# A change to a kernel

A Trainium2 kernel in raw Bass. Each change is traced through the code before it is run; then its result is given, and at the end why.

## The inputs

The reference program's inputs, by name, type and shape:

~~~text
L0_attn_x: float32 [8, 512, 512]
L0_attn_w_qkv: float32 [512, 1536]
L0_attn_w_o: float32 [512, 512]
L0_ffn_ln1_w: float32 [512]
L0_ffn_ln2_w: float32 [512]
L0_ffn_kv_d_w: float32 [512, 128]
L0_ffn_q_d_w: float32 [512, 128]
L0_ffn_k_u_w: float32 [128, 256]
L0_ffn_v_u_w: float32 [128, 512]
L0_ffn_q_u_w: float32 [128, 256]
L0_ffn_rope_k_w: float32 [512, 256]
L0_ffn_rope_q_w: float32 [128, 256]
L0_ffn_o_w: float32 [512, 512]
L0_ffn_sh_gate: float32 [512, 256]
L0_ffn_sh_up: float32 [512, 256]
L0_ffn_sh_down: float32 [256, 512]
L0_ffn_r_gate: float32 [7, 512, 256]
L0_ffn_r_up: float32 [7, 512, 256]
L0_ffn_r_down: float32 [7, 256, 512]
L0_ffn_router_w: float32 [512, 7]
L0_ffn_router_b: float32 [7]
~~~

## The kernel

This version passes the check below. Parts that the changes do not touch are left out, as marked.

~~~python
import collections
import itertools
from contextlib import ExitStack
import numpy as np
import concourse.bass as bass
from concourse import mybir
F32 = mybir.dt.float32
F32R = mybir.dt.float32r
BF16 = mybir.dt.bfloat16
U32 = mybir.dt.uint32
ALU = mybir.AluOpType
ACT = mybir.ActivationFunctionType
P = 128
D = 512
CT = D // P
T = 512
TT = T // P
NH = 16
HD = D // NH
GH = P // HD
NG = NH // GH
RD = HD // 2
LAT = D // 4
FF = 256
FT = FF // P
NR = 7
# ... lines 27 to 32 left out
OUTS = NG + 1
# ... lines 34 to 37 left out
WIDE = CT * FF
CHUNKS = 3 * WIDE // 512
# ... lines 40 to 48 left out
    def bank(self, name):
        return self.tensor[:, self.at(name), :]
    def full(self, name):
        return self.filled, self.number[name] + 1
# ... lines 53 to 137 left out
    if step in ("Y", "LAT"):
# ... lines 139 to 157 left out
    for share, step in core:
# ... lines 159 to 174 left out
    for j, (first, apart) in enumerate(((0.08, 0.03), (0.22, 0.04), (0.42, 0.03), (0.58, 0.03))):
# ... lines 176 to 208 left out
        if step in ("KR", "KU") and which[1] == 0:
            yield step, which[0]
        if step in ("V", "Y", "LAT") and which[2] == 0:
# ... lines 212 to 216 left out
        if step in ("S", "M"):
            yield step, *which
def attention_layers(nc, x, weights, tables, ln1_w, x1_out, xin_kept, h_out, summed, x_slots, blocks):
    w_qkv, w_o, kv_d, q_d, k_u, v_u, q_u, rope_k, rope_q, o_w = weights
    cores = 2 * blocks
    order = list(attention_order(cores))
    with ExitStack() as ctx:
        def sb(name, shape, dt=F32):
            return ctx.enter_context(nc.sbuf_tensor(name, shape, dt))
        def semaphore(name):
            return ctx.enter_context(nc.semaphore(name))
# ... lines 228 to 241 left out
        ones = sb("ones", [P, HD])
        minus_half = sb("minus_half", [P, TT])
        mask = sb("mask", [P, T])
        rows = sb("rows", [P, TT, D])
        normed = sb("normed", [P, TT, D])
        xT = sb("XT", [P, CT, T])
# ... lines 248 to 260 left out
        stats = sb("stats", [P, 3, TT, 6])
# ... lines 262 to 269 left out
        out_ps = ctx.enter_context(nc.psum_tensor("out_ps", [P, 512], F32))
        sum_ps = ctx.enter_context(nc.psum_tensor("sum_ps", [P, 512], F32))
# ... lines 272 to 275 left out
        consts = semaphore("consts")
# ... lines 277 to 282 left out
        stats_done = [semaphore(f"stats_done{n}") for n in range(3)]
# ... lines 284 to 321 left out
        with nc.Block() as block:
# ... lines 323 to 613 left out
            def _(dve):
# ... lines 615 to 662 left out
                def rotate_keys(n):
# ... lines 664 to 666 left out
                    for m in (n, n + 1):
                        if m >= NG:
                            dve.wait_ge(*middle.full(("kT", m - NG)))
                        to = qk[:, m % NG, 1, :, :].rearrange("p t (h s d) -> p t h s d", h=GH, s=2)
# ... lines 671 to 678 left out
                def maxima(n, h, part):
# ... lines 680 to 684 left out
                    for t in ((0, 1), (2,), (3,))[part]:
# ... lines 686 to 690 left out
                        first = P * 2 * (t == 1)
                        width = P * (t + 1)
                        ins = dve.tensor_tensor_reduce(
# ... lines 694 to 753 left out
            def _(pe):
                def tile_of(rows_T, c, t):
                    return rows_T[:, c, t * P:(t + 1) * P]
                def columns(p, k):
                    name = "XT", p, k
                    s, a = core_of(p)
                    pe.wait_ge(*middle.empty(name))
                    if k == 0 and a == 0:
                        pe.wait_ge(first_normed, TT * (s + 1))
                    if k == 0 and a == 1:
                        pe.wait_ge(xr_done, TT * (s + 1))
                    for t in range(TT):
                        ins = pe.transpose(tile_of(middle.tensor, middle.at(name), t), normed[:, t, k * P:(k + 1) * P],
                                           ident[:, :])
                    ins.then_inc(middle.filled, 1)
                def latents(p, m, c):
# ... lines 770 to 772 left out
                    ins = pe.matmul(middle.bank(name), wlat[:, c, m, :], xT[:, c, :], start=(c == 0), stop=(c == CT - 1))
                    if c == CT - 1:
                        ins.then_inc(middle.filled, 1)
                def project(n, which, t):
# ... lines 777 to 785 left out
                    to = tile_of(middle.tensor, middle.at(name), t)
                    if a == 0:
                        first = which * D + g * P
                        for c in range(CT):
                            ins = pe.matmul(to, tile_of(xT, c, t), wqkv[:, c, first:first + P],
                                            start=(c == 0), stop=(c == CT - 1))
                    else:
                        ins = pe.matmul(to, tile_of(latT, 1, t),
# ... lines 794 to 797 left out
                def rotated_keys(n, t):
                    name = "KR", n
                    first = n % NG * GH * RD
# ... lines 801 to 805 left out
                    for c in range(CT):
                        ins = pe.matmul(tile_of(middle.tensor, middle.at(name), t), tile_of(xT, c, t),
# ... lines 808 to 810 left out
                def plain_keys(n, t):
                    name = "KU", n
                    first = n % NG * GH * RD
# ... lines 814 to 817 left out
                    ins = pe.matmul(tile_of(middle.tensor, middle.at(name), t), tile_of(latT, 0, t),
# ... lines 819 to 821 left out
                def transpose_group(n, which):
# ... lines 823 to 827 left out
                    for t in range(TT):
                        ins = pe.transpose(tile_of(middle.tensor, middle.at(name), t), qk[:, n % NG, which, t, :],
                                           ident[:, :])
                    ins.then_inc(middle.filled, 1)
                def values(p, t, c):
# ... lines 833 to 835 left out
                    if core_of(p)[1] == 0:
                        ins = pe.matmul(middle.bank(name), tile_of(xT, c, t), wqkv[:, c, 2 * D:3 * D],
                                        start=(c == 0), stop=(c == CT - 1))
                    else:
                        mine = slice(c * P, (c + 1) * P)
                        ins = pe.matmul(middle.bank(name)[:, mine], tile_of(latT, 0, t), wvu[:, mine],
# ... lines 842 to 844 left out
                def scores(n, h, part):
# ... lines 846 to 850 left out
                    for t in ((0, 1), (2,), (3,))[part]:
                        width = max(2 * P, P * (t + 1))
                        first = 2 * P * (t == 1)
                        ins = pe.matmul(score.bank(name)[:, first:first + width],
# ... lines 855 to 865 left out
                def scores_less_max(n, j, h):
# ... lines 867 to 869 left out
                    first = min(P * j, T - 2 * P)
# ... lines 871 to 875 left out
                def times_v(n, j):
# ... lines 877 to 883 left out
                    for h in range(GH):
                        head = (GH * g + h) * HD
                        ins = pe.matmul(out_ps[h * HD:(h + 1) * HD, P * j:T], v[:, c % 2, j, head:head + HD],
                                        probs[j][:, h, :], start=(j == 0), stop=(j == TT - 1))
                    ins.then_inc(pv_done, 1)
                def sums(n):
                    pe.wait_ge(added, 2 * (n + 1))
                    for j in (0, TT - 1):
                        for h in range(GH):
                            ins = pe.matmul(sum_ps[h * HD:(h + 1) * HD, P * j:T], ones[:, :], probs[j][:, h, :],
                                            start=(j == 0), stop=(j == TT - 1))
                    ins.then_inc(sum_done, 1)
                def output(f, t, c):
# ... lines 897 to 902 left out
                    ins = pe.matmul(middle.bank(name), tile_of(outT, (NG * f + c) % OUTS, t), wo[:, core_of(f)[1], c, :],
# ... lines 904 to 907 left out
                for step, *which in order:
# ... lines 909 to 930 left out
                    if step == "ST":
# ... lines 932 to 937 left out
                        output(*which)
TOP = 2
# ... lines 940 to 957 stand in the diff
                        for kind, n in self.kinds]
        self.unit_of = {o: u for u, o in enumerate(self.opening)}
    def __len__(self):
        return len(self.kinds)
    def weights(self, u):
        kind, n = self.kinds[u]
        return {"early": 0, "routed": n + 1, "late": self.routed + 1}[kind]
    def home(self, o):
        return self.unit_of[o] % 2 if o in self.unit_of else 2
    def closing(self):
        late = list(range(EARLY, self.blocks))
        early = list(range(EARLY))
        order = [s for pair in zip(late, early) for s in pair]
        return order + early[len(late):]
def expert_order(units):
    blocks, routed, sequences = units.blocks, units.routed, units.sequences
    count = len(units)
    closing = units.closing()
    def opening(o, c):
        return [("XT", o, c)]
    def splits(u, first, last):
        if u + 1 < count and units.weights(u + 1) != units.weights(u):
            return [("SW", units.weights(u + 1), k) for k in range(first, last)]
        return []
    def closing_of(m):
# ... lines 983 to 1007 stand in the diff
                yield "LH", u + 1
        yield "GU", u, 0, 0
# ... lines 1010 to 1071 stand in the diff
        more = u + 1 < count
        o = units.opening[u + 1] if more else None
        yield "OUT", u - 1
        if kind == "routed":
# ... lines 1076 to 1083 stand in the diff
            yield "XT", o, 0
        yield from splits(u, 0, 3)
        yield "GU", u, 0, 1
        yield "FA", u, 0
        if more:
            yield "XT", o, 1
        yield "AH", u, 0
        yield from splits(u, 3, 5)
        yield "GU", u, 1, 0
        yield "TA", u, 1
        if more:
            yield "XT", o, 2
        yield from splits(u, 5, 6)
# ... lines 1097 to 1099 left out
        if more:
            yield "XT", o, 3
        if more and units.kinds[u + 1][0] == "routed":
            yield "EX", n + 1
        if late > 0:
# ... lines 1105 to 1115 stand in the diff
    assert blocks == REGION
    routed = (TOP * blocks * T + NR * (T - 1)) // T
    units = Units(blocks, routed)
    order = list(expert_order(units))
    sequences, closing = units.sequences, units.closing()
    NOBODY = blocks * T
    FAR = 2 * blocks * T
    with ExitStack() as ctx:
        def sb(name, shape, dt=F32):
            return ctx.enter_context(nc.sbuf_tensor(name, shape, dt))
        def semaphore(name):
            return ctx.enter_context(nc.semaphore(name))
# ... lines 1128 to 1136 left out
        ahead = sb("ahead", [P, P])
        ones = sb("ones2", [P, P])
# ... lines 1139 to 1141 left out
        hsum = sb("hsum", [P, 2, TT, D])
        xr = sb("xr", [P, XR, TT, ROW])
# ... lines 1144 to 1149 left out
        y = sb("y", [P, GIVEN, TT, D])
# ... lines 1151 to 1154 left out
        where = sb("where", [P, TT, 8], U32)
        wheref = sb("wheref", [P, TT, TOP])
        den = sb("den", [P, TT])
# ... lines 1158 to 1164 stand in the diff
        mine = sb("mine", [P, TOP, TT, NR])
        slotf = sb("slotf", [P, TOP, TT])
        slot = sb("slot", [P, blocks, TOP, TT], U32)
# ... lines 1168 to 1171 left out
        turn = sb("turn", [P, routed])
# ... lines 1173 to 1179 left out
        before = sb("before", [P, routed])
# ... lines 1181 to 1189 left out
        stats = sb("stats2", [P, TT, 6])
# ... lines 1191 to 1196 left out
            return Ring(tensor, semaphore(f"{name}_filled"), [semaphore(f"{name}_freed{k}") for k in range(n)], names)
        kinds = {"XT": "xT", "LG": "z", "ZT": "zT", "RK": "rank"}
        into = ring("into", 2, [(("gate", "up")[n], u, m) for u in range(len(units)) for m in range(FT) for n in range(2)])
# ... lines 1200 to 1206 stand in the diff
        router_high = semaphore("router_high")
        router_low = semaphore("router_low")
        split_high = semaphore("split_high")
        split_low = semaphore("split_low")
        x_in = [semaphore(f"x_in{n}") for n in range(XR)]
# ... lines 1212 to 1218 stand in the diff
        xr_done = semaphore("xr_done2")
        x_high = semaphore("x_high")
        x_low = semaphore("x_low")
# ... lines 1222 to 1225 left out
        routed_done = semaphore("routed_done")
# ... lines 1227 to 1229 left out
        table_done = semaphore("table_done")
        goal_step = semaphore("goal_step")
# ... lines 1232 to 1239 stand in the diff
        close_step = semaphore("close_step")
# ... lines 1241 to 1251 stand in the diff
                return h_added, TT * n + t + 1
            if kind == "routed":
                return y_done, TT * n + t + 1
            return late_added, TT * (n - EARLY) + t + 1
        with nc.Block() as block:
            @block.sync
            def _(sp):
# ... lines 1259 to 1264 left out
                def load_weights(i):
                    if i > 0:
                        sp.wait_ge(split_high, CHUNKS * i)
                        sp.wait_ge(split_low, CHUNKS * i)
# ... lines 1269 to 1278 left out
                def rows_free(o):
                    b = o - XR
                    if b >= 0:
                        sp.wait_ge(*opening.full(("xT", b, CT - 1)))
# ... lines 1283 to 1289 stand in the diff
                    s = sequences[o]
                    rows_free(o)
                    sp.dma_start(xr[:, o % XR, :, 0:D], h_in[s:s + 1, :, :].rearrange(rows, p=P)).then_inc(x_in[o % XR], 16)
                def keep_normed(o):
# ... lines 1294 to 1300 stand in the diff
                    if k == 0:
                        for b in range(blocks):
                            sp.wait_ge(scattered[b], 16 * TOP * TT)
                    if k < routed:
                        place_of = sp.value_load(table[0:1, 1, k:k + 1], min_val=0, max_val=NR * REGION - 1)
                        sp.dma_start(xr[:, o % XR].rearrange("p j c -> p (j c)").unsqueeze(1),
# ... lines 1307 to 1312 stand in the diff
                    if s >= 2:
                        sp.wait_ge(h_kept, 16 * (s - 1))
                    sp.dma_start(hsum[:, s % 2], h_in[s:s + 1, :, :].rearrange(rows, p=P)).then_inc(h_in_done[s % 2], 16)
                def keep_h(s):
                    sp.wait_ge(h_added, TT * (s + 1))
                    if s > 0:
# ... lines 1319 to 1341 stand in the diff
                    if step == "LS":
                        load_small()
                    if step == "LW":
# ... lines 1345 to 1347 left out
                    if step == "LR":
                        load_tile(blocks + which[0])
                    if step == "XT" and which[1] == CT - 1 and which[0] < blocks and sequences[which[0]] >= EARLY:
# ... lines 1351 to 1362 stand in the diff
                pool.memset(ones[:, :], 1.0).then_inc(consts_step, 1)
                pool.memset(upto[:, :, :], 1.0).then_inc(consts_step, 1)
                pool.memset(minus_half[:, :], -0.5).then_inc(consts, 1)
                pool.wait_ge(consts_step, 3)
                pool.affine_select(out=ident[:, :], in_=ident[:, :], compare_op=ALU.not_equal, fill=1.0,
                                   base=0, pattern=[[-1, P]], channel_multiplier=1).then_inc(consts, 1)
# ... lines 1369 to 1374 stand in the diff
                          allow_small_or_imprecise_dtypes=True).then_inc(consts, 1)
                pool.iota(steps[:, :], pattern=[[T, REGION]], base=0, channel_multiplier=0,
                          allow_small_or_imprecise_dtypes=True).then_inc(consts, 1)
                pool.iota(turn[:, :], pattern=[[1, routed]], base=0, channel_multiplier=0,
                          allow_small_or_imprecise_dtypes=True).then_inc(consts, 1)
                pool.affine_select(out=ahead[:, :], in_=ones[:, :], compare_op=ALU.is_ge, fill=0.0,
                                   base=-1, pattern=[[1, P]], channel_multiplier=-1).then_inc(consts, 1)
                pool.affine_select(out=upto[:, :, :], in_=upto[:, :, :], compare_op=ALU.is_ge, fill=0.0,
                                   base=0, pattern=[[1, NR], [-1, NR]], channel_multiplier=0).then_inc(consts, 1)
                pool.iota(offset[:, :], pattern=[[REGION * T, NR]], base=0, channel_multiplier=0,
                          allow_small_or_imprecise_dtypes=True).then_inc(consts, 1)
                pool.iota(token[:, :], pattern=[[P, TT]], base=-FAR, channel_multiplier=1,
                          allow_small_or_imprecise_dtypes=True).then_inc(consts, 1)
                pool.iota(nobody[:, :], pattern=[[0, 1]], base=NOBODY, channel_multiplier=1,
                          allow_small_or_imprecise_dtypes=True).then_inc(consts, 1)
                def row_scale(o):
                    pool.wait_ge(squared, TT * (o + 1))
# ... lines 1392 to 1398 left out
                def scatter(o):
                    pool.wait_ge(placed, o + 1)
                    for j in range(TOP):
                        for t in range(TT):
                            pool.indirect_dma_start(
                                out=flat_slots, out_offset=bass.IndirectOffsetOnAxis(ap=slot[:, o, j, t:t + 1], axis=0),
                                in_=xr[:, o % XR, t, :], in_offset=None).then_inc(scattered[o], 16)
# ... lines 1406 to 1446 left out
            def _(act):
# ... lines 1448 to 1477 left out
                def logits(o):
                    act.wait_ge(*opening.full(("z", o)))
                    act.activation(zT[0:NR, :], opening.bank(("z", o))[0:NR, :], ACT.Identity, bias=rb[:, 0:1])\
                       .then_inc(opening.release(("z", o)), 1)
                def chances(o):
                    act.wait_ge(*opening.full(("zT", o)))
                    if o > 0:
                        act.wait_ge(routed_done, o)
# ... lines 1486 to 1488 left out
                def take_y(u):
                    k = units.kinds[u][1]
                    if k >= GIVEN:
                        act.wait_ge(*given(k - GIVEN))
                    act.wait_ge(goal_done, k + 1)
                    for t in range(TT):
                        act.wait_ge(*down.full((u, t)))
                        act.activation(y[:, k % GIVEN, t, :], down.bank((u, t)), ACT.Copy, scale=gain[:, k % XR, t:t + 1])\
                           .then_inc(y_done, 1)
                def tanh(u, m):
                    act.wait_ge(*into.full(("gate", u, m)))
                    if u > 0:
                        act.wait_ge(act_low, (u - 1) * FT + m + 1)
                    act.activation(acts[:, m, :], into.bank(("gate", u, m)), ACT.Tanh, scale=0.5).then_inc(tanh_done, 1)
                def high_acts(u, m):
                    act.wait_ge(*into.out(("up", u, m)))
                    if u > 0:
                        act.wait_ge(*down.full((u - 1, TT - 1)))
                    act.activation(acth[:, m, :], acts[:, m, :], ACT.Copy).then_inc(act_high, 1)
                def close_norm(s):
# ... lines 1509 to 1515 stand in the diff
                for step, *which in order:
                    if step == "WR":
# ... lines 1518 to 1520 left out
                    if step == "NM":
                        normed(*which)
                    if step == "XT":
                        high_rows(*which)
                    if step == "LG":
# ... lines 1526 to 1537 left out
            def _(dve):
                def split(i, k):
                    n, half_of = divmod(k, 2)
                    mine_ = slice(half_of * 512, half_of * 512 + 512)
                    dve.wait_ge(split_high, CHUNKS * i + k + 1)
# ... lines 1543 to 1561 left out
                def routing(o):
                    done = o * ROUTE
                    s = sequences[o]
                    beside = xr[:, o % XR, :, D:ROW]
# ... lines 1566 to 1576 left out
                    dve.tensor_tensor(den[:, :], best[:, :, 0], best[:, :, 1], ALU.add).then_inc(route_step, 1)
# ... lines 1578 to 1584 left out
                    for j in range(TOP):
                        dve.tensor_tensor(chosen[:, j, :, :], number[:, :].unsqueeze(1).to_broadcast([P, TT, NR]),
                                          wheref[:, :, j].unsqueeze(2).to_broadcast([P, TT, NR]), ALU.is_equal)\
                           .then_inc(route_step, 1)
                    dve.tensor_tensor(beside[:, :, 0], best[:, :, 1], rden[:, :], ALU.mult)
                    dve.tensor_tensor(beside[:, :, 1], apart[:, :], rden[:, :], ALU.mult)
                    dve.tensor_copy(beside[:, :, 2], wheref[:, :, 0])
# ... lines 1592 to 1598 stand in the diff
                def placing(o):
                    name = "rank", o
                    done = o * PLACE
                    dve.wait_ge(*opening.full(name))
                    counted = opening.bank(name)
                    dve.tensor_tensor(place[:, :, :], counted[:, 0:TT * NR].rearrange("p (t e) -> p t e", t=TT),
                                      offset[:, :].unsqueeze(1).to_broadcast([P, TT, NR]), ALU.add)\
                       .then_inc(table_step, 1)
                    dve.tensor_tensor(base[:, :], base[:, :], counted[:, TT * NR:(TT + 1) * NR], ALU.add)\
# ... lines 1608 to 1610 left out
                    dve.tensor_tensor(mine[:, :, :, :].rearrange("p j t e -> p j (t e)"),
                                      chosen[:, :, :, :].rearrange("p j t e -> p j (t e)"),
                                      place[:, :, :].rearrange("p t e -> p (t e)").unsqueeze(1)
                                      .to_broadcast([P, TOP, TT * NR]), ALU.mult).then_inc(table_step, 1)
                    dve.wait_ge(*opening.out(name))
                    dve.tensor_tensor(offset[:, :], base[:, :], region[:, :], ALU.add).then_inc(table_step, 1)
                    done += 2
                    dve.wait_ge(table_step, done)
                    dve.tensor_reduce(slotf[:, :, :].rearrange("p j t -> p (j t)"),
                                      mine[:, :, :, :].rearrange("p j t e -> p (j t) e"),
                                      mybir.AxisListType.X, ALU.add).then_inc(table_step, 1)
# ... lines 1622 to 1671 left out
                def goals(k):
                    beside = xr[:, (blocks + k) % XR, :, D:ROW]
# ... lines 1674 to 1678 left out
                    dve.scalar_tensor_tensor(out=gain[:, k % XR, :], in0=beside[:, :, 2], scalar=expert[:, k:k + 1],
                                             in1=beside[:, :, 1], op0=ALU.is_equal, op1=ALU.mult).then_inc(goal_step, 1)
# ... lines 1681 to 1683 left out
                    dve.tensor_tensor(gain[:, k % XR, :], gain[:, k % XR, :], beside[:, :, 0], ALU.add).then_inc(goal_step, 1)
                    dve.wait_ge(goal_step, 3 * k + 3)
                    dve.tensor_copy(goal[:, k % XR, :], goalf[:, :]).then_inc(goal_done, 1)
# ... lines 1687 to 1691 left out
                def full_acts(u, m):
                    dve.wait_ge(*into.out(("gate", u, m)))
                    dve.wait_ge(*into.full(("up", u, m)))
                    dve.scalar_tensor_tensor(out=acts[:, m, :], in0=acts[:, m, :], scalar=1.0 / 16.0,
                                             in1=into.bank(("up", u, m)), op0=ALU.mult, op1=ALU.mult)\
# ... lines 1697 to 1700 left out
                def add_shared(u):
                    s = units.kinds[u][1]
                    dve.wait_ge(h_in_done[s % 2], 16 * (s // 2 + 1))
                    for t in range(TT):
                        dve.wait_ge(*down.full((u, t)))
                        dve.tensor_tensor(hsum[:, s % 2, t, :], down.bank((u, t)), hsum[:, s % 2, t, :], ALU.add)\
# ... lines 1707 to 1725 stand in the diff
                            dve.wait_ge(shift_done, m - 1)
# ... lines 1727 to 1736 stand in the diff
                for step, *which in order:
                    if step == "SQ":
# ... lines 1739 to 1744 left out
                    if step == "XT":
                        low_rows(*which)
                    if step == "ZT":
# ... lines 1748 to 1767 left out
            def _(pe):
                def product(to, pairs, first=True, last=True):
                    for n, (left, right) in enumerate(pairs):
                        ins = pe.matmul(to, left, right, start=(first and n == 0), stop=(last and n == len(pairs) - 1))
# ... lines 1772 to 1775 left out
                def transposed_rows(o, c):
# ... lines 1777 to 1780 left out
                    if c == 0 and o >= blocks:
                        pe.wait_ge(x_in[o % XR], 16 * (o // XR + 1))
                    for t in range(TT):
                        ins = pe.transpose(opening.bank(name)[:, t * P:(t + 1) * P], xr[:, o % XR, t, c * P:(c + 1) * P],
                                           ident[:, :])
                    ins.then_inc(opening.filled, 1)
                def logits(o):
# ... lines 1788 to 1790 left out
                    pe.wait_ge(*opening.out(("xT", o, CT - 1)))
                    pe.wait_ge(*opening.out(("xT", o, CT - 2)))
                    pairs = []
                    for c in range(CT):
                        pairs += three((wrh, xh), (wrl, xl), np.s_[:, c, :], np.s_[:, units.home(o), c, :])
                    product(opening.bank(("z", o))[0:NR, :], pairs).then_inc(opening.filled, 1)
                def logits_by_token(o):
# ... lines 1798 to 1800 left out
                    for t in range(TT):
                        ins = pe.transpose(opening.bank(name)[:, t * P:(t + 1) * P], zT[:, t * P:(t + 1) * P], ident[:, :])
                    ins.then_inc(opening.filled, 1)
                def rank(o):
                    name = "rank", o
# ... lines 1806 to 1817 stand in the diff
                    o = units.opening[u]
                    if m == 0 and n == 0:
                        pe.wait_ge(split_low, CHUNKS * (i + 1))
                        pe.wait_ge(*opening.out(("xT", o, CT - 1)))
                        pe.wait_ge(*opening.out(("xT", o, CT - 2)))
                    name = ("gate", "up")[n], u, m
                    pairs = []
                    for c in range(CT):
                        first = c * FF + m * P
                        pairs += three((wh, xh), (wl, xl), np.s_[:, i % 2, n, first:first + P],
                                       np.s_[:, units.home(o), c, :])
                    pe.wait_ge(*into.empty(name))
                    product(into.bank(name), pairs).then_inc(into.filled, 1)
                def out_of_hidden(u, m):
                    i = units.weights(u)
                    pe.wait_ge(act_low, u * FT + m + 1)
                    for t in range(TT):
                        if m == 0 and u > 0:
                            pe.wait_ge(*evacuated(u - 1, t))
                        ins = product(down.bank((u, t)),
                                      three((acth, wh), (actl, wl), np.s_[:, m, t * P:(t + 1) * P],
                                            np.s_[:, i % 2, 2, m * D:(m + 1) * D]),
                                      first=(m == 0), last=(m == FT - 1))
                        if m == FT - 1:
                            ins.then_inc(down.filled, 1)
                pe.wait_ge(consts, N_POOL)
# ... lines 1844 to 1856 left out
def build(nc, a, out, blocks):
    kept = [nc.dram_tensor(name, (blocks, T, D), F32, kind="Internal").ap() for name in ("x1_kept", "xin_kept", "h_kept")]
    x_slots = nc.dram_tensor("x_slots", (NR * REGION, P, TT * ROW), F32, kind="Internal").ap()
    summed = nc.dram_tensor("h_summed", (blocks * T + P, D), F32, kind="Internal").ap()
    normed = nc.dram_tensor("normed_kept", (blocks - EARLY, T, D), F32, kind="Internal").ap()
# ... lines 1862 to 1875 left out
def kernel(**inputs):
# ... lines 1877 to 1882 left out
    for to, of in (("gates", "gate"), ("ups", "up"), ("downs", "down")):
        shared, routed = np.asarray(inputs.pop(f"L0_ffn_sh_{of}")), np.asarray(inputs.pop(f"L0_ffn_r_{of}"))
# ... lines 1885 to 1893 left out
    blocks = inputs["L0_attn_x"].shape[0]
# ... lines 1895 to 1898 left out
~~~

## The check

Each version is built for the chip and then run in the instruction-level simulator with its race detector on. The run must end, and the outputs must be finite and agree with the reference within bounds. A version can fail by a data race, a semaphore race, a deadlock, NaN or inf, wrong values, a read of memory that it has not written, or a refusal by the build. The simulator fills memory that was never written with NaN and refuses most reads of bytes that still belong to an earlier tile. The race detector takes semaphore waits and drains, with what follows from them, as order. Queue order serves between TensorE's matmuls and transposes, except in the row-tile case below; on another engine it does not order a compute instruction's write after an earlier compute instruction's read, whatever the distance. It also counts as data races, when nothing orders them, two engines on one PSUM bank and 32-partition quadrant, reads included; two matmuls from different row tiles of one tiling mode into one bank and quadrant; and two Pool instructions in which different Q7 cores both read or both write the same 16 partitions, the cores being counted from each operand's start partition. A wait on an engine's compute instruction covers its earlier compute instructions. Most reads of SBUF or PSUM bytes last written under another tensor's name are refused, padding included.

## Change 1, to the kernel above

~~~diff
--- before.py
+++ after.py
@@ -940,18 +940,19 @@
 REGION = 8
 XR = 4
 ROW = D + 4
-EARLY = 5
+EARLY = 4
 GIVEN = 3
+SUMS = 2 + GIVEN
 def opened_sequences(blocks):
-    late = iter(range(EARLY, blocks))
-    order = [0]
-    for s in range(1, EARLY):
-        order += [*itertools.islice(late, 1), s]
-    return order + list(late)
+    late = list(range(EARLY, blocks))
+    beside = [[late[u], u + 1] for u in range(EARLY - 1)]
+    beside[-1][1:1] = late[EARLY - 1:]
+    return beside
 class Units:
     def __init__(self, blocks, routed):
         self.blocks, self.routed = blocks, routed
-        self.sequences = opened_sequences(blocks)
+        self.beside = opened_sequences(blocks)
+        self.sequences = [0] + [s for some in self.beside for s in some]
         self.kinds = [("early", s) for s in range(EARLY)] + [("routed", k) for k in range(routed)] + \
                      [("late", s) for s in range(EARLY, blocks)]
         self.opening = [self.sequences.index(n) if kind == "early" else blocks + n + (routed - EARLY) * (kind == "late")
@@ -983,25 +984,26 @@
         yield "CA", closing[m]
         if m > 0:
             yield "CO", closing[m - 1]
-            if m + 1 < blocks:
-                yield "LB", closing[m + 1]
+            yield "ST", m - 1
+            if m - 1 + XR < blocks:
+                yield "LX1", m - 1 + XR
+            if m - 1 + SUMS < blocks:
+                yield "LSM", m - 1 + SUMS
         yield "CN", closing[m]
     yield from [("LX", 0), ("LS",), ("LW", 0), ("LX", 1), ("LX", 2), ("LX", 3), ("LH", 0), ("LH", 1)]
     yield from [("SQ", 0), ("NM", 0), ("WR",), *(("XT", 0, c) for c in range(CT)), ("SQ", 1), *(("SW", 0, k) for k in range(CHUNKS)),
                 ("NM", 1), ("SQ", 2)]
-    opened, ranked, squared = 1, 0, 3
+    nexts = iter([[("NM", 2), ("SQ", 3)], [("NM", 3), ("SQ", 4)], [("NM", 4), ("SQ", 5)], [("NM", 5), ("SQ", 6)],
+                  [("NM", 6), ("SQ", 7)], [("NM", 7)]])
+    opened = 1
     for u in range(EARLY):
-        pair = [o for o in (opened, opened + 1) if o < blocks] if u + 1 < EARLY else []
-        if u + 1 == EARLY - 1:
-            pair = [opened]
-        opened += len(pair)
-        nexts = [o for o in range(squared, min(blocks, squared + 2))]
-        squared += len(nexts)
-        waiting = [o for o in range(ranked, opened)]
-        ranked = opened
-        first, second = (pair + [None, None])[:2]
-        if u == EARLY - 1:
-            first = blocks
+        some = list(range(opened, opened + len(units.beside[u]))) if u + 1 < EARLY else [blocks]
+        opened += len(some)
+        first, second, third = (some + [None, None])[:3]
+        def columns(o, *which):
+            return [("XT", o, c) for c in which] if o is not None else []
+        def routed_too(step, o):
+            return [(step, o)] if o is not None and o < blocks else []
         if u > 0:
             yield "OUT", u - 1
             if u + 1 < EARLY:
@@ -1010,62 +1012,46 @@
         yield "TA", u, 0
         if u == 0:
             yield "LG", 0
-        if first is not None:
-            yield from [("XT", first, 0), ("XT", first, 1)]
+        yield from columns(first, 0, 1)
         if u == 0:
             yield "ZT", 0
-        if u == EARLY - 1:
-            yield from splits(u, 0, 3)
+        yield from splits(u, 0, 3)
         yield "GU", u, 0, 1
         yield "FA", u, 0
-        if first is not None:
-            yield from [("XT", first, 2), ("XT", first, 3)]
+        yield from columns(first, 2, 3)
         yield "AH", u, 0
-        if u == EARLY - 1:
-            yield from splits(u, 3, CHUNKS)
+        yield from splits(u, 3, CHUNKS)
         if u == 0:
-            yield from [("RK", 0), ("NM", 2)]
-        elif nexts:
-            yield "NM", nexts[0] - 1
-        if nexts:
-            yield "SQ", nexts[0]
+            yield "RK", 0
+        yield from next(nexts, [])
         yield "GU", u, 1, 0
-        if first is not None and first < blocks:
-            yield "LG", first
+        yield from routed_too("LG", first)
         yield "TA", u, 1
-        if second is not None:
-            yield from [("XT", second, 0), ("XT", second, 1)]
-        if first is not None and first < blocks:
-            yield "ZT", first
+        yield from columns(second, 0, 1)
+        yield from routed_too("ZT", first)
         yield "GU", u, 1, 1
         yield "FA", u, 1
-        if second is not None:
-            yield "XT", second, 2
+        yield from columns(second, 2)
         yield "AH", u, 1
-        if second is not None:
-            yield "XT", second, 3
-        if nexts:
-            yield "NM", nexts[0]
-        if len(nexts) > 1:
-            yield "SQ", nexts[1]
-        if first is not None and first < blocks:
-            yield "RK", first
-        if second is not None:
-            yield "LG", second
+        yield from columns(second, 3)
+        yield from next(nexts, [])
+        yield from routed_too("RK", first)
+        yield from routed_too("LG", second)
         yield "DN", u, 0
-        if second is not None:
-            yield "ZT", second
+        yield from columns(third, 0, 1)
+        yield from routed_too("ZT", second)
         yield "DN", u, 1
-        if second is not None:
-            yield "RK", second
+        yield from columns(third, 2, 3)
+        yield from routed_too("RK", second)
+        yield from routed_too("LG", third)
+        yield from routed_too("ZT", third)
+        yield from routed_too("RK", third)
+        yield from [("LX", o) for o in range(4 + 2 * u, min(6 + 2 * u, blocks))]
+        if u == EARLY - 2:
+            yield "TB",
+            yield from [("LW", 1), ("LR", 0), ("LR", 1)]
         if u == EARLY - 1:
             yield "EX", 0
-        if opened == blocks and waiting:
-            yield "TB",
-            yield from [("LW", 1)]
-        yield from [("LX", o) for o in range(4 + 2 * u, min(6 + 2 * u, blocks))]
-        if u + 2 == EARLY:
-            yield from [("LR", 0), ("LR", 1)]
     for u in range(EARLY, count):
         kind, n = units.kinds[u]
         late = n - EARLY if kind == "late" else -1
@@ -1076,8 +1062,10 @@
             yield "LW", n + 2
         if u + 2 < count:
             yield "LR", units.opening[u + 2] - blocks
-        if late == 0:
-            yield from [("LB", closing[0]), ("LB", closing[1])]
+        if late >= 0:
+            yield "LX1", late
+        if late == 1:
+            yield from [("LSM", m) for m in range(SUMS)]
         yield "GU", u, 0, 0
         yield "TA", u, 0
         if more:
@@ -1105,11 +1093,12 @@
             yield from closing_of(2 * late - 2)
         yield "DN", u, 0
         yield "DN", u, 1
-        if 0 < late < blocks - EARLY - 1:
+        if late > 0:
             yield from closing_of(2 * late - 1)
-    for m in range(2 * (blocks - EARLY) - 3, blocks):
+    for m in range(2 * (blocks - EARLY) - 2, blocks):
         yield from closing_of(m)
     yield "CO", closing[-1]
+    yield "ST", blocks - 1
 def expert_layer(nc, h_in, x1_in, ln2_w, weights, kept, out, blocks):
     gates, ups, downs, router_w, router_b = weights
     x_slots, summed, normed_kept = kept
@@ -1158,7 +1147,7 @@
         apart = sb("apart", [P, TT])
         rden = sb("rden", [P, TT])
         chosen = sb("chosen", [P, TOP, TT, NR])
-        either = sb("either", [P, TT, NR])
+        either = sb("either", [P, TT + 1, NR])
         place = sb("place", [P, TT, NR])
         base = sb("base", [P, NR])
         offset = sb("offset", [P, NR])
@@ -1200,7 +1189,7 @@
         down = ring("down", TT, [(u, t) for u in range(len(units)) for t in range(TT)])
         opening = ring("opening", 2, [(kinds[step], *which) for step, *which in order if step in kinds])
         small_in = semaphore("small_in")
-        N_SMALL, N_POOL = 3, 13
+        N_SMALL, N_POOL = 3, 14
         consts = semaphore("consts2")
         consts_step = semaphore("consts2_step")
         raw_in = semaphore("raw_in")
@@ -1212,7 +1201,7 @@
         h_in_done = [semaphore(f"h_in{n}") for n in range(2)]
         h_added = semaphore("h_added")
         h_kept = semaphore("h_kept")
-        xn_kept = semaphore("xn_kept")
+        xn_kept = [semaphore(f"xn_kept{s}") for s in range(blocks - EARLY)]
         squared = semaphore("squared")
         padded_done = semaphore("padded2_done")
         rms_done = semaphore("rms_done")
@@ -1232,8 +1221,8 @@
         goal_done = semaphore("goal_done")
         y_done = semaphore("y_done")
         y_given = [semaphore(f"y_given{n}") for n in range(GIVEN)]
-        back_in = [semaphore(f"back_in{n}") for n in range(2)]
-        x1_in_done = [semaphore(f"x1_in{n}") for n in range(2)]
+        back_in = [semaphore(f"back_in{n}") for n in range(SUMS)]
+        x1_in_done = [semaphore(f"x1_in{n}") for n in range(XR)]
         late_added = semaphore("late_added")
         stats_done = semaphore("stats2_done")
         meanvar_done = semaphore("meanvar2_done")
@@ -1241,11 +1230,16 @@
         shift_done = semaphore("shift2_done")
         closed = semaphore("closed")
         out_ready = semaphore("out_ready")
-        stored = [semaphore(f"stored{n}") for n in range(2)]
+        stored = [semaphore(f"stored{n}") for n in range(XR)]
         rows = "o (t p) c -> p (o t) c"
         flat_slots = x_slots.rearrange("k p (j c) -> (k p j) c", c=ROW)
         def given(k):
             return y_given[k % GIVEN], 16 * TT * (k // GIVEN + 1)
+        def sums_of(m):
+            n = m % SUMS
+            return hsum[:, n] if n < 2 else y[:, n - 2]
+        def x1_of(m):
+            return xr[:, (blocks + routed + m) % XR, :, 0:D]
         def evacuated(u, t):
             kind, n = units.kinds[u]
             if kind == "early":
@@ -1283,7 +1277,7 @@
                     if 0 <= b < blocks:
                         sp.wait_ge(scattered[b], 16 * TOP * TT)
                         if sequences[b] >= EARLY:
-                            sp.wait_ge(xn_kept, 16 * (sequences[b] - EARLY + 1))
+                            sp.wait_ge(xn_kept[sequences[b] - EARLY], 16)
                     if blocks <= b < blocks + routed:
                         sp.wait_ge(goal_done, b - blocks + 1)
                 def load_x(o):
@@ -1294,7 +1288,7 @@
                     s = sequences[o]
                     sp.wait_ge(xr_done, TT * (o + 1))
                     sp.dma_start(normed_kept[s - EARLY:s - EARLY + 1, :, :].rearrange(rows, p=P), xr[:, o % XR, :, 0:D])\
-                      .then_inc(xn_kept, 16)
+                      .then_inc(xn_kept[s - EARLY], 16)
                 def load_tile(o):
                     rows_free(o)
                     k = o - blocks
@@ -1307,6 +1301,7 @@
                                      x_slots[bass.ds(place_of, 1), :, :].rearrange("k p n -> p k n"))\
                           .then_inc(x_in[o % XR], 16)
                     else:
+                        sp.wait_ge(xn_kept[k - routed], 16)
                         sp.dma_start(xr[:, o % XR, :, 0:D], normed_kept[k - routed:k - routed + 1, :, :].rearrange(rows, p=P))\
                           .then_inc(x_in[o % XR], 16)
                 def load_h(s):
@@ -1319,23 +1314,26 @@
                         sp.wait_ge(h_kept, 16 * s)
                     sp.dma_start(summed[s * T:(s + 1) * T, :].rearrange("(t p) c -> p t c", p=P), hsum[:, s % 2])\
                       .then_inc(h_kept, 16)
-                def load_back(s):
-                    m = closing.index(s)
+                def load_sums(m):
+                    s = closing[m]
                     if m == 0:
                         sp.wait_ge(h_kept, 16 * EARLY)
                         for k in range(routed - GIVEN, routed):
                             sp.wait_ge(*given(k))
-                    if m >= 2:
-                        sp.wait_ge(out_ready, TT * (m - 1))
-                    sp.dma_start(hsum[:, m % 2], summed[s * T:(s + 1) * T, :].rearrange("(t p) c -> p t c", p=P))\
-                      .then_inc(back_in[m % 2], 16)
-                    if m >= 2:
-                        sp.wait_ge(stored[m % 2], 16 * (m // 2))
-                    sp.dma_start(y[:, m % 2], x1_in[s:s + 1, :, :].rearrange(rows, p=P)).then_inc(x1_in_done[m % 2], 16)
-                def store(s):
-                    m = closing.index(s)
+                    if m >= SUMS:
+                        sp.wait_ge(out_ready, TT * (m - SUMS + 1))
+                    sp.dma_start(sums_of(m), summed[s * T:(s + 1) * T, :].rearrange("(t p) c -> p t c", p=P))                      .then_inc(back_in[m % SUMS], 16)
+                def load_x1(m):
+                    s = closing[m]
+                    if m < XR:
+                        sp.wait_ge(*opening.full(("xT", blocks + routed + m, CT - 1)))
+                    else:
+                        sp.wait_ge(stored[m % XR], 16 * (m // XR))
+                    sp.dma_start(x1_of(m), x1_in[s:s + 1, :, :].rearrange(rows, p=P)).then_inc(x1_in_done[m % XR], 16)
+                def store(m):
+                    s = closing[m]
                     sp.wait_ge(out_ready, TT * (m + 1))
-                    sp.dma_start(out[s:s + 1, :, :].rearrange(rows, p=P), y[:, m % 2]).then_inc(stored[m % 2], 16)
+                    sp.dma_start(out[s:s + 1, :, :].rearrange(rows, p=P), x1_of(m)).then_inc(stored[m % XR], 16)
                 for step, *which in order:
                     if step == "LX":
                         load_x(*which)
@@ -1351,12 +1349,14 @@
                         keep_normed(which[0])
                     if step == "OUT" and units.kinds[which[0]][0] == "early":
                         keep_h(units.kinds[which[0]][1])
-                    if step == "LB":
-                        load_back(*which)
-                    if step == "CO":
+                    if step == "LSM":
+                        load_sums(*which)
+                    if step == "LX1":
+                        load_x1(*which)
+                    if step == "ST":
                         store(*which)
-                for n in range(2):
-                    sp.wait_ge(stored[n], 16 * (blocks // 2))
+                for n in range(XR):
+                    sp.wait_ge(stored[n], 16 * (blocks // XR))
             @block.gpsimd
             def _(pool):
                 pool.memset(ident[:, :], 0.0).then_inc(consts_step, 1)
@@ -1369,6 +1369,7 @@
                 pool.memset(zT[:, :], 0.0).then_inc(consts, 1)
                 pool.memset(chance[:, :, :], -1.0).then_inc(consts, 1)
                 pool.memset(base[:, :], 0.0).then_inc(consts, 1)
+                pool.memset(either[:, TT, :], 0.0).then_inc(consts, 1)
                 pool.iota(number[:, :], pattern=[[1, NR]], base=0, channel_multiplier=0,
                           allow_small_or_imprecise_dtypes=True).then_inc(consts, 1)
                 pool.iota(region[:, :], pattern=[[REGION * T, NR]], base=0, channel_multiplier=0,
@@ -1509,7 +1510,7 @@
                     m = closing.index(s)
                     act.wait_ge(shift_done, m + 1)
                     for t in range(TT):
-                        act.activation(hsum[:, m % 2, t, :], hsum[:, m % 2, t, :], ACT.Identity,
+                        act.activation(sums_of(m)[:, t, :], sums_of(m)[:, t, :], ACT.Identity,
                                        bias=shift[:, m % 2, t:t + 1], scale=rstd[:, m % 2, t:t + 1]).then_inc(closed, 1)
                 act.wait_ge(consts, N_POOL)
                 act.wait_ge(small_in, 16 * N_SMALL)
@@ -1592,7 +1593,7 @@
                     dve.tensor_scalar(beside[:, :, 3], token[:, :], float(s * T), None, ALU.add).then_inc(route_step, 1)
                     done += 3
                     dve.wait_ge(route_step, done)
-                    dve.tensor_tensor(either[:, :, :], chosen[:, 0], chosen[:, 1], ALU.add).then_inc(routed_done, 1)
+                    dve.tensor_tensor(either[:, 0:TT, :], chosen[:, 0], chosen[:, 1], ALU.add).then_inc(routed_done, 1)
                     assert done == (o + 1) * ROUTE
                 PLACE = 4
                 TABLE = blocks * PLACE + 12
@@ -1707,19 +1708,19 @@
                            .then_inc(h_added, 1)
                 def close_stats(s):
                     m = closing.index(s)
-                    dve.wait_ge(back_in[m % 2], 16 * (m // 2 + 1))
+                    dve.wait_ge(back_in[m % SUMS], 16 * (m // SUMS + 1))
                     if s >= EARLY:
                         u = units.kinds.index(("late", s))
                         for t in range(TT):
                             dve.wait_ge(*down.full((u, t)))
-                            dve.tensor_tensor(hsum[:, m % 2, t, :], down.bank((u, t)), hsum[:, m % 2, t, :], ALU.add)\
+                            dve.tensor_tensor(sums_of(m)[:, t, :], down.bank((u, t)), sums_of(m)[:, t, :], ALU.add)\
                                .then_inc(late_added, 1)
                     for t in range(TT):
                         if s >= EARLY:
                             dve.wait_ge(late_added, TT * (s - EARLY) + t + 1)
                         if m > 0:
                             dve.wait_ge(meanvar_done, TT * m)
-                        dve.bn_stats(stats[:, t, :], hsum[:, m % 2, t, :]).then_inc(stats_done, 1)
+                        dve.bn_stats(stats[:, t, :], sums_of(m)[:, t, :]).then_inc(stats_done, 1)
                     for t in range(TT):
                         dve.wait_ge(stats_done, TT * m + t + 1)
                         if m >= 2:
@@ -1727,10 +1728,10 @@
                         dve.bn_aggr(meanvar[:, m % 2, t, :], stats[:, t, :]).then_inc(meanvar_done, 1)
                 def close(s):
                     m = closing.index(s)
-                    dve.wait_ge(x1_in_done[m % 2], 16 * (m // 2 + 1))
+                    dve.wait_ge(x1_in_done[m % XR], 16 * (m // XR + 1))
                     for t in range(TT):
                         dve.wait_ge(closed, TT * m + t + 1)
-                        dve.tensor_tensor(y[:, m % 2, t, :], hsum[:, m % 2, t, :], y[:, m % 2, t, :], ALU.add)\
+                        dve.tensor_tensor(x1_of(m)[:, t, :], sums_of(m)[:, t, :], x1_of(m)[:, t, :], ALU.add)\
                            .then_inc(out_ready, 1)
                 dve.wait_ge(consts, N_POOL)
                 dve.wait_ge(small_in, 16 * N_SMALL)
@@ -1806,12 +1807,12 @@
                     to = opening.bank(name)
                     pe.wait_ge(*opening.empty(name))
                     pe.wait_ge(routed_done, o + 1)
-                    pe.matmul(to[:, 0:TT * NR], ahead[:, :], either[:, :, :].rearrange("p t e -> p (t e)"),
+                    pe.matmul(to[:, 0:(TT + 1) * NR], ahead[:, :], either[:, :, :].rearrange("p t e -> p (t e)"),
                               start=True, stop=False)
                     for t in range(TT):
-                        for later in range(t + 1, TT + 1):
-                            ins = pe.matmul(to[:, later * NR:(later + 1) * NR], ones[:, :], either[:, t, :],
-                                            start=False, stop=(t == TT - 1))
+                        later = slice((t + 1) * NR, (TT + 1) * NR)
+                        ins = pe.matmul(to[:, later], ones[:, :], either[:, t, :].unsqueeze(1).to_broadcast([P, TT - t, NR]),
+                                        start=False, stop=(t == TT - 1))
                     ins.then_inc(opening.filled, 1)
                 def into_hidden(u, m, n):
                     i = units.weights(u)
~~~

### Trace

**1. Hunks in order.**
- `EARLY` goes 5→4, `SUMS = 5`, and `opened_sequences` returns per-unit lists.
- `closing_of` gains `ST`, `LX1` and `LSM`. The early units get up to three openings, and `nexts` becomes a literal list.
- The late units issue `LX1` and `LSM`. The closing ranges move.
- `either` grows to five rows, `N_POOL` goes 13→14, and a Pool memset is added.
- `xn_kept` becomes one semaphore per sequence. `back_in` has 5, `x1_in_done` and `stored` have 4.
- `sums_of` covers `hsum` and `y`; `x1_of` uses `xr`. The close code follows them.
- `rank` uses a 35-column first matmul and then broadcast operands.

**2. Numbers.** `blocks` = 8 and `routed` = (8192 + 3577)//512 = 22, so there are 30 units. `late` = 4..7. `beside` = [[4,1],[5,2],[6,3]], and the slice insertion makes the last [6,7,3]. `sequences` = [0,4,1,5,2,6,7,3]. The early units open 0, 2, 4, 7; routed k opens 8+k; late s opens 30..33. Every sequence appears once.

**3. Norm schedule.** The prologue gives SQ 0–2 and NM 0–1. u=0 adds NM 2, SQ 3, NM 3, SQ 4. u=1 adds NM 4, SQ 5, NM 5, SQ 6. u=2 adds NM 6, SQ 7, NM 7. XT 6 follows NM 6, and XT 7 (after `DN 2,0`) follows NM 7. SQ 4 needs LX 4, which waits `scattered[0]`; RK 0 precedes SQ 3. SQ 6 needs `scattered[2]`, from RK 2 in u=0. SQ 7 needs `scattered[3]` and `xn_kept[1]`, from RK 3 and XT 3 in u=1. No cycle appears in the printed waits.

**4. Does opening 6 overwrite `xh` home 2 while LG 5 reads it?** Openings 5 and 6 both have home 2 and are now adjacent. The waits in `high_rows` are left out. The PE order is LG 5, then XT 6 c0, so any wait on the full xT bank of opening 6 covers LG 5's reads. That wait is also needed to read the bank at all. Opening 7 has home 1, last read by unit 1's GU.

**5. `zT`, `either` and the two opening banks.** ACT `logits(o)` writes `zT` after `opening.full(("z", o))`, so ZT o-1 must precede LG o on PE. In u=2 the order is LG 5, ZT 5, RK 5, LG 6, ZT 6, RK 6, LG 7, ZT 7, RK 7, which holds. For `either`, `placing(6)` waits for the full rank bank at RK 6, before routing 7 can rewrite it; the DVE dispatch itself is left out. The bank for ZT 7 comes from RK 6, which `placing(6)` releases first. No circular need arises.

**6. Table and weights.** TB, LW 1, LR 0 and LR 1 come at the end of u=2, after RK 7. `load_tile(8)` waits for all eight `scattered`. The wait between table and `value_load` is not printed; TB still precedes LR. `splits` is empty until u=3, where it gives chunks 0–2 and 3–5, `CHUNKS` = 6 in all. XT 8 in u=3 has its rows from LR 0.

**7. `xn_kept`.** keep_normed runs for openings 1, 3, 5, 6, giving indices 0, 1, 2, 3. `rows_free` for LR 1 (b=5) waits index 2, and LR 2 (b=6) waits index 3. The late loads add `sp.wait_ge(xn_kept[k - routed], 16)`. Each semaphore has one DMA, so the full 16 means landed data, as the Trainium skill's "DMA: Bandwidth & Descriptors" states.

**8. `LX1` slots.** m=0..3 use slots 2, 3, 0, 1, held by openings 30..33. Each waits for the fourth transpose of its opening, issued one unit earlier. Could a later tile load hit the slot? Opening 34 does not exist. `goals` read only routed rows, and `gain` is a separate tensor. LX1 4..7 follow ST 0..3 and wait `stored[m % XR]` at 16. The final wait is 16·2 on each of four semaphores, matching two stores apiece.

**9. `LSM` slots.** m=0,1 take `hsum`; m=2,3,4 take `y[0..2]`. Removed with `load_back` were waits on `out_ready` and `stored`. The new code waits `h_kept` 64 and `given(19..21)`: semaphore 1 at 7 rounds, 2 at 7, 0 at 8, which equals all uses of each. That frees all three `y` buffers and finalises `summed`. m=5,6,7 wait `out_ready` 4, 8, 12, the last reads of sums 0, 1, 2. `back_in[m % SUMS]` expects 16, then 32 for m≥5, as incremented.

**10. Close order.** `closing` = [4,0,5,1,6,2,7,3]. u=27 runs closings 0 and 1, u=28 runs 2 and 3, u=29 runs 4 and 5, the tail 6 and 7. CA for sequence 4 precedes `DN 27`, whose PE wait on `late_added` it satisfies. Sequences 5 and 6 precede DN 28 and 29. CO 1 and CO 2 run in u=28, after LX1 1 and 2; CO 3 in u=29 follows LX1 3. `late_added` counts 4, 8, 12, 16 in sequence order. On SP, LX1 4 waits for ST 0, directly before it, which needs only CO 0 with x1 0 and sums 0 already loaded.

**11. `either` and the constants.** The visible `consts` increments were 14 against 13, with `nobody` last and outside the wait. Now there are 15 against 14: the wait still reaches through `token`, and the new memset is sixth, hence covered. The uncovered `nobody` is the same instruction; its reader is not printed. DVE writes `either[:, 0:TT, :]`, disjoint from row 4.

**12. `rank`.** The first matmul writes 35 columns with `start=True`; row 4 being zero puts zero in columns 28..34. Then t=0 writes columns 7..34 with 4×7 values, t=1 14..34 with 3×7, t=3 28..34 with 1×7. Each later tile gets all earlier counts and the last block the total, as before. The skill's "PSUM — Partial Sum Buffer" says a matmul without `first_mm` adds where the bit is set, and all 35 columns are set now. The moving operand has a zero middle step and matching element count. Whether the builder objects to a 3-D operand beside a 2-D output is not stated in the Trainium skill; counts agree and partitions sit in dim 0.

**13. Space and shapes.** `either` grows by 28 bytes per partition; other buffers are reused. `x1_of(m)[:, t, :]` and `sums_of(m)[:, t, :]` are both [128, 512]. Ten semaphores are added; the total cannot be formed. How the attention layer seeds `summed` for sequence 4 is left out.

**14. Weighing.** No printed line leads to a fault. The riskiest access is the x1 load into `xr` while late tiles use that ring; `opening.full(("xT", blocks + routed + m, CT - 1))` closes it. The second is sums into `y`, closed by `given(k)` for the last three k. What remains is the broadcast operand and unseen lines depending on `EARLY`. The forecast is a pass.

Verdict before the run: it passes the check (chance of passing: 79 in 100).

### Result

The version passed the check. It also gave the right result on a Trainium2 chip.

## Why change 1 passed

A near version failed with a semaphore race:

~~~text
SemaphoreRace: SP (I-22661) waits for semaphore $193 xn_kept >= 48, which can be met by SP (I-22611) (incremented it to 48) and also by SP (I-22613) (incremented it to 64): on hardware the wait may pass after either.
~~~

From that version to this one:

~~~diff
--- before.py
+++ after.py
@@ -1202,5 +1202,5 @@
         h_added = semaphore("h_added")
         h_kept = semaphore("h_kept")
-        xn_kept = semaphore("xn_kept")
+        xn_kept = [semaphore(f"xn_kept{s}") for s in range(blocks - EARLY)]
         squared = semaphore("squared")
         padded_done = semaphore("padded2_done")
@@ -1278,5 +1278,5 @@
                         sp.wait_ge(scattered[b], 16 * TOP * TT)
                         if sequences[b] >= EARLY:
-                            sp.wait_ge(xn_kept, 16 * (sequences[b] - EARLY + 1))
+                            sp.wait_ge(xn_kept[sequences[b] - EARLY], 16)
                     if blocks <= b < blocks + routed:
                         sp.wait_ge(goal_done, b - blocks + 1)
@@ -1289,5 +1289,5 @@
                     sp.wait_ge(xr_done, TT * (o + 1))
                     sp.dma_start(normed_kept[s - EARLY:s - EARLY + 1, :, :].rearrange(rows, p=P), xr[:, o % XR, :, 0:D])\
-                      .then_inc(xn_kept, 16)
+                      .then_inc(xn_kept[s - EARLY], 16)
                 def load_tile(o):
                     rows_free(o)
@@ -1302,4 +1302,5 @@
                           .then_inc(x_in[o % XR], 16)
                     else:
+                        sp.wait_ge(xn_kept[k - routed], 16)
                         sp.dma_start(xr[:, o % XR, :, 0:D], normed_kept[k - routed:k - routed + 1, :, :].rearrange(rows, p=P))\
                           .then_inc(x_in[o % XR], 16)
~~~

The easiest place to break is the shared DMA count. `beside` ends in [6, 7, 3], so sequences 6 and 7 are openings 5 and 6. SP issues both `keep_normed` DMAs before `("LR", 1)`, whose `rows_free(9)` looks at b = 5.

In the near version that wait was `xn_kept >= 48`. `LX 7` had already waited for 32, and the DMAs for sequences 6 and 7 were then both in flight. The message names increments to 48 and 64 meeting the wait; matching its ids to these calls is likely, as it prints no source lines. The Trainium skill's "DMA: Bandwidth & Descriptors" gives the same warning: two DMAs in flight on one semaphore can fill each other's count, and it advises one semaphore per in-flight slot. Passing early could let the load into slot 9 % 4 = 1 overwrite rows that the sequence 6 store still reads, where the two run on different DMA engines; within one ring the later write comes after the earlier read.

Now `.then_inc(xn_kept[s - EARLY], 16)` and `sp.wait_ge(xn_kept[sequences[b] - EARLY], 16)` pair one DMA with one wait. With `EARLY` = 5, the kept openings were 1, 3 and 5, and each count was waited for in `rows_free` before the next store, so one semaphore served. The new wait in `load_tile` is redundant: loads 5, 7, 9 and 10 already wait on indices 0 to 3 on SP.

The trace in hindsight. The forecast was right. Step 7 decided it: indices 0, 1, 2, 3 for openings 1, 3, 5, 6, with "Each semaphore has one DMA". It did not say that openings 5 and 6 being adjacent makes a shared count unsafe, and step 14 ranked the `xr` and `y` reuse higher. The simulator pass settles that the build accepts the broadcast operand of step 12 and that the ten added semaphores of step 13, whose total is not printed, fit. Steps 4, 5 and 6 leaned on left-out lines: the waits in `high_rows`, the DVE dispatch and the wait between table and `value_load`. Step 11 left the reader of `nobody` open, and step 13 the seeding of `summed`; the chip's right result agrees with both but proves no order.

To carry over. When a reordering puts two DMAs that increment one semaphore next to each other, check whether the second's increments are ordered after the wait that counts only the first, or after the first's increments; if neither, that wait can be met by either, and giving each its own semaphore cures it.
